# A change to a kernel

A Trainium2 kernel in raw Bass. Each change is traced through the code before it is run; then its result is given, and at the end why.

## The inputs

From the reference program:

~~~python
kernel_name = 'mk_conv_attn_hybrid_d2_conv_nchw384_r2_262ab9'
~~~

The reference program's inputs, by name, type and shape:

~~~text
x: float32 [32, 192, 32, 32]
L0_conv_w_qkv: float32 [576, 192]
L0_conv_b_qkv: float32 [576]
L0_conv_temperature: float32 [8, 1, 1]
L0_conv_w_proj: float32 [192, 192]
L0_conv_b_proj: float32 [192]
L1_attn_Wq: float32 [192, 192]
L1_attn_Wk: float32 [192, 192]
L1_attn_Wv: float32 [192, 192]
L1_ffn_W1: float32 [768, 192]
L1_ffn_b1: float32 [768]
L1_ffn_W2: float32 [192, 768]
L1_ffn_b2: float32 [192]
~~~

## The kernel

This version passes the check below. Parts that the changes do not touch are left out, as marked.

~~~python
from contextlib import ExitStack
import numpy as np
import concourse.bass as bass
from concourse import mybir
F32 = mybir.dt.float32
F16 = mybir.dt.float16
BF16 = mybir.dt.bfloat16
ALU = mybir.AluOpType
ACT = mybir.ActivationFunctionType
AX = mybir.AxisListType
RMAX = bass.bass_isa.ReduceOp.max
RADD = bass.bass_isa.ReduceOp.add
P = 128
C = 192
CH = C // 2
NTOK = 1024
TT = NTOK // P
XH = 8
XD = C // XH
NH = 6
D = C // NH
HID = 4 * C
MH = HID // P
NGROUPS = 5
LN_EPS = 1e-5
Q_EPS = 1e-5
QB = 128.0
NORM_EPS2 = 1e-24
MASKED = -1e30
WTOP = 16.0
UNITS = NH * TT
TRIPLES = UNITS // 3
CHUNKS = [(n, c0, min(4, (n % 24) // 3 + 1 - c0)) for n in range(UNITS) for c0 in range(0, (n % 24) // 3 + 1, 4)]
PT_PER = len(CHUNKS) // 2
LAST_SLOT = 3 * (TRIPLES - 1) + 7
STEPS = ["xt0", "xt1", "xt2", "xt3", "g0", "g1", "wg0", "wg1", "na", "u", "mt", "t0", "t1", "t2", "t3",
         "z0", "z1", "z2", "z3", "qk0", "qk1", "qk2", "qk3", "qk4", "qk5", "v0", "v1", "v2", "v3"]
FREES = {"wg0": 2, "wg1": 2, "mt": 2}
FRONT_STEPS = len(STEPS)
FRONT_FREES = sum(FREES.get(s, 1) for s in STEPS)
def freed(step):
    return sum(FREES.get(s, 1) for s in STEPS[:STEPS.index(step) + 1])
SLOTS = {"xt0": 0, "xt1": 1, "xt2": 2, "xt3": 3, "g0a": 4, "g0": 5, "g1a": 6, "g1": 7, "wg0": 9, "wg1": 10,
         "na": 12, "u": 18, "mt": 20, "t0": 22, "t1": 23, "t2": 24, "t3": 25, "z0": 32, "z1": 33, "z2": 34,
         "z3": 35, "qk0": 36, "qk1": 37, "qk2": 38, "qk3": 39, "qk4": 40, "qk5": 41, "v0": 42, "v1": 43,
         "v2": 44, "v3": 45}
SMALL_SLOTS = {"norms": 13, "logits": 14, "xexp": 15, "attn": 16, "ln_stats": 26, "ln_norm": 29, "ln_lo": 30}
def hybrid_kernel(nc, x, wa, wb, wv, wpt, bp, temp, w3, w1, b1, w2, b2, out):
    B = x.shape[0]
    GS = B // NGROUPS
    assert GS % 2 == 0 and B - NGROUPS * GS == 2
    ctx = ExitStack()
    with ctx:
        def sb(name, shape, dt=F32):
            return ctx.enter_context(nc.sbuf_tensor(name, shape, dt))
        def sem(name):
            return ctx.enter_context(nc.semaphore(name))
        ident = sb("ident", [P, P])
        ident16 = sb("ident16", [P, P], F16)
# ... lines 60 to 64 left out
        WT = sb("WT", [CH + 1, 2, 2 * C])
        WV = sb("WV", [CH, 2, C + 1])
        WPT = sb("WPT", [CH, 2, C])
        IADD = sb("IADD", [CH + 1, 2, C])
# ... lines 69 to 75 left out
        B2 = sb("B2", [P, 2, C])
        sc = sb("sc", [P, 64])
        X = sb("X", [CH + 1, 2, NTOK])
        XT = sb("XT", [P, TT, C + 1])
        Z = XT[:, :, 0:C]
        zt = sb("zt", [P, 3, NTOK], F16)
        small = zt[:, :, :].rearrange("p a b -> p (a b)").bitcast(F32)
        G = small[0:CH + 1, 0:2 * (C + 1)].rearrange("p (a b) -> p a b", a=2)
        TK = small[0:CH + 1, 386:386 + 2 * C].rearrange("p (a b) -> p a b", a=2)
        U = small[0:CH, 770:770 + 2 * C].rearrange("p (a b) -> p a b", a=2)
        LOG = small[0:CH, 1154:1154 + 2 * CH].rearrange("p (a b) -> p a b", a=2)
        ATT = sb("ATT", [CH, 2, CH])
        NK = sb("NK", [CH, C + 2])
        MT = sb("MT", [CH + 1, 2, C])
        hi_z = sb("hi_z", [P, 3 * NTOK], F16)
        QKH = hi_z[:, :].rearrange("p (a b) -> p a b", a=3)
        zcat = hi_z[:, :].rearrange("p (a b) -> p a b", a=TT)
        PROD = hi_z[0:CH + 1, :].bitcast(F32)[:, 0:4 * C].rearrange("p (a b) -> p a b", a=2)
        T0 = sb("T0", [P, 2, TT, C])
        QS0 = sb("QS0", [P, NH, NTOK], F16)
        KS0 = sb("KS0", [P, NH, NTOK], F16)
        V0 = sb("V0", [P, TT, C])
        odd = sb("odd", [P, GS * 3 * NTOK if GS * 3 * NTOK > 18432 else 18432], F16)
        QS1 = odd[:, 0:6144].rearrange("p (a b) -> p a b", a=NH)
        KS1 = odd[:, 6144:12288].rearrange("p (a b) -> p a b", a=NH)
        QKL = odd[:, 12288:15360].rearrange("p (a b) -> p a b", a=3)
        V1 = odd[:, 15360:18432].bitcast(F32).rearrange("p (a b) -> p a b", a=TT)
        QS, KS, V = [QS0, QS1], [KS0, KS1], [V0, V1]
# ... lines 104 to 108 left out
        PS = work[:, 0:2048].rearrange("p (a b) -> p a b", a=2)
        PTS = work[:, 2048:6144].rearrange("p (a b) -> p a b", a=4)
        H = work[:, :].rearrange("p (h m n) -> p h m n", h=2, m=MH)
        JUNK = work[:, 0:2048].rearrange("p (a b) -> p a b", a=4)
        OS = work[0:CH, 0:2048].rearrange("p (h c n) -> p h c n", h=2, c=2)
        OT = work[:, 2048:2048 + 2 * 4 * C].rearrange("p (h n) -> p h n", h=2)
# ... lines 115 to 122 left out
        scratch = T1[:, :, :, :].rearrange("p a b c -> p (a b c)")
        W3f = sb("W3f", [P, 3, 3 * C]) if GS < 6 else scratch[:, 0:1728].rearrange("p (a b) -> p a b", a=3)
        W1f = sb("W1f", [P, 3, HID]) if GS < 6 else scratch[:, 1728:4032].rearrange("p (a b) -> p a b", a=3)
        W1c = sb("W1c", [P, 3, HID]) if GS < 6 else scratch[:, 4032:6336].rearrange("p (a b) -> p a b", a=3)
        W2f = sb("W2f", [P, MH, C]) if GS < 6 else scratch[:, 6336:7488].rearrange("p (a b) -> p a b", a=MH)
        W2c = sb("W2c", [P, MH, C]) if GS < 6 else scratch[:, 7488:8640].rearrange("p (a b) -> p a b", a=MH)
        amax, wscale, vback = sc[:, 0:3], sc[:, 3:6], sc[:, 6:7]
        qkback, qkprod = sc[:, 7:8], sc[:, 8:9]
        sum1, sum2 = sc[:, 10:15], sc[:, 15:20]
        run1, run2, gam1, gam2 = sc[:, 20:21], sc[:, 21:22], sc[:, 22:23], sc[:, 23:24]
        ge, gr, r1, c1 = sc[:, 24:25], sc[:, 25:26], sc[:, 26:27], sc[:, 27:28]
        ge2, gr2, r2, c2, c2n = sc[:, 28:29], sc[:, 29:30], sc[:, 30:31], sc[:, 31:32], sc[:, 32:33]
        clip_hi, clip_lo, rb1 = sc[:, 33:39], sc[:, 39:45], sc[:, 45:51]
        rqt = sc[0:CH, 51:53]
        xmax, xsum = sc[0:CH, 53:55], sc[0:CH, 55:57]
        rsum3 = sc[:, 57:60]
        xrec = sc[0:CH, 60:62]
        half = sc[:, 62:63]
        S = ctx.enter_context(nc.psum_tensor("S", [P, 2, 1024], F32))
        PT = [ctx.enter_context(nc.psum_tensor(f"PT{i}", [P, 512], F32)) for i in range(2)]
        OUT = ctx.enter_context(nc.psum_tensor("OUT", [P, 512], F32))
        FR = ctx.enter_context(nc.psum_tensor("FR", [P, 512], F32))
        Y = [S[:, i // 2, 512 * (i % 2):512 * (i % 2) + 512] for i in range(4)]
        ZP = [FR, OUT]
# ... lines 147 to 152 left out
        x_in = sem("x_in")
        front_full = sem("front_full")
        front_free = sem("front_free")
        norm2_made = sem("norm2_made")
        rnorm_made = sem("rnorm_made")
        xsoft = sem("xsoft")
        xexp_made = sem("xexp_made")
        ln_step = sem("ln_step")
        rstd_made = sem("rstd_made")
        zlo_made = sem("zlo_made")
        qkhi_made = sem("qkhi_made")
        qklo_made = sem("qklo_made")
        stacked = sem("stacked")
        scores_full = sem("scores_full")
        max_made = sem("max_made")
        exp_made = sem("exp_made")
        probs_read = sem("probs_read")
        pt_full = [sem(f"pt_full{i}") for i in range(2)]
        pt_free = [sem(f"pt_free{i}") for i in range(2)]
        pv_made = sem("pv_made")
        oT_made = sem("oT_made")
        o_back = sem("o_back")
        t1_step = sem("t1_step")
        ln2_step = sem("ln2_step")
        rstd2_made = sem("rstd2_made")
# ... lines 178 to 198 left out
        def groups(e, body, tail):
            with e.Fori(0, NGROUPS) as g:
                with e.Fori(0, GS // 2) as p:
                    body(e.snap(g * (GS // 2) + p), p)
                tail(g)
        LAST = NGROUPS * GS // 2
        def after(pair, u, per, n):
            return pair * (2 * per) + (u * per + n)
        def front_of(slot, run, parts):
            for name, at in parts:
                if at == slot:
                    run(name)
        def alone(e):
            e.sem_inc(passed, 1)
        block = ctx.enter_context(nc.Block())
        @block.sync
        def _(sp):
            for dst, src in ((WT[0:CH + 1, 0, :], wa), (WT[0:CH, 1, :], wb), (WV[:, :, :], wv), (WPT[:, :, :], wpt),
                             (tempc[:, :], temp), (W3f[:, :, :], w3), (W1f[:, :, :], w1), (B1[:, :], b1),
                             (W2f[:, :, :], w2), (B2[:, :, :], b2)):
                sp.dma_start(dst, src).then_inc(w_in, 16)
            sp.wait_ge(cst_made, 11)
            sp.dma_start(IADD[CH:CH + 1, 0, :], bp).then_inc(bias_in, 16)
            def load_x(b):
                sp.dma_start(X[0:CH, :, :], x[b].rearrange("(c p) n -> p c n", p=CH)).then_inc(x_in, 16)
            def front(pair, u, more):
                if more:
                    sp.wait_ge(front_full, after(pair, u, FRONT_STEPS, STEPS.index("t3") + 1))
                    load_x(pair * 2 + (u + 1))
                for m in range(3):
                    sp.wait_ge(qklo_made, after(pair, u, 6, 2 * m + 2))
                    for r in range(4):
                        i = 4 * m + r
                        stack = (QS if i < NH else KS)[u % 2]
                        srcs = (QKH, QKL, QKH, QKL) if i < NH else (QKH, QKH, QKL, QKL)
                        for part in range(4):
                            sp.dma_start(stack[32 * part:32 * part + 32, i % NH, :],
                                         srcs[part][32 * r:32 * r + 32, m, :]).then_inc(stacked, 16)
            def store(b, hf, n):
                sp.wait_ge(os_made, n)
                sp.dma_start(out[b].rearrange("(c p) n -> p c n", p=CH)[:, :, 512 * hf:512 * hf + 512],
                             OS[:, hf, :, :]).then_inc(stored, 16)
            sp.sem_inc(stored, 16)
            load_x(0)
            front(0, 0, True)
            def pair_body(pair, p):
                for u in range(2):
                    front(pair, u + 1, True)
            def group_tail(g):
                with sp.Fori(0, GS) as b:
                    for hf in range(2):
                        store(g * GS + b, hf, g * (2 * GS) + b * 2 + (hf + 1))
            groups(sp, pair_body, group_tail)
            front(LAST, 1, False)
            for u in range(2):
                for hf in range(2):
                    store(2 * LAST + u, hf, 4 * LAST + 2 * u + hf + 1)
            sp.wait_ge(stored, 16 * (2 * B + 1))
        @block.gpsimd
        def _(pool):
# ... lines 259 to 280 left out
            pool.wait_ge(prep, 3)
            pool.partition_all_reduce(amax, sc[:, 33:36], P, RMAX).then_inc(prep_all, 1)
            pool.wait_ge(prep, 3 + 2 * NGROUPS)
            pool.partition_all_reduce(sc[:, 10:20], sc[:, 36:46], P, RADD).then_inc(prep_all, 1)
            pool.wait_ge(prep, 3 + 2 * NGROUPS + 3)
            pool.tensor_tensor(qkback, qkprod, half, ALU.pow).then_inc(prep_all, 1)
            def front(pair, u):
                pool.wait_ge(norm2_made, after(pair, u, 1, 1))
                pool.tensor_tensor(NK[:, :], NK[:, :], halfneg[0:CH, :], ALU.pow).then_inc(rnorm_made, 1)
                pool.wait_ge(ln_step, after(pair, u, 25, 16))
                pool.tensor_tensor(rstd[:, :], mv[:, :, 1], epst[:, :], ALU.add).then_inc(rstd_made, 1)
                pool.wait_ge(rstd_made, after(pair, u, 2, 1))
                pool.tensor_tensor(rstd[:, :], rstd[:, :], halfneg[:, 0:TT], ALU.pow).then_inc(rstd_made, 1)
                pool.wait_ge(ln_step, after(pair, u, 25, 25))
                pool.tensor_tensor(zcat[:, :, C:2 * C], Z, zcat[:, :, 0:C], ALU.subtract).then_inc(zlo_made, 1)
            front(0, 0)
            def pair_body(pair, p):
                for u in range(2):
                    front(pair, u + 1)
            def group_tail(g):
                with pool.Fori(0, GS) as b:
                    ab = pool.snap(g * GS + b)
                    pool.wait_ge(ln2_step, ab * 25 + 16)
                    pool.tensor_tensor(rstd[:, :], mv[:, :, 1], epst[:, :], ALU.add).then_inc(rstd2_made, 1)
                    pool.wait_ge(rstd2_made, ab * 2 + 1)
                    pool.tensor_tensor(rstd[:, :], rstd[:, :], halfneg[:, 0:TT], ALU.pow).then_inc(rstd2_made, 1)
                    pool.wait_ge(ln2_step, ab * 25 + 25)
                    pool.tensor_tensor(zcat[:, :, C:2 * C], Z, zcat[:, :, 0:C], ALU.subtract).then_inc(z2lo_made, 1)
                pool.wait_ge(max1_step, (g + 1) * (GS * 14 + 1))
                alone(pool)
                pool.partition_all_reduce(gam1, run1, P, RMAX).then_inc(gam1_made, 1)
                pool.wait_ge(max2_step, (g + 1) * (GS * 2 + 1))
                alone(pool)
                pool.partition_all_reduce(gam2, run2, P, RMAX).then_inc(gam2_made, 1)
# ... lines 315 to 317 left out
        def _(pe):
# ... lines 319 to 323 left out
            def front_part(name, pair, u):
# ... lines 325 to 363 left out
                elif name == "u":
                    pe.wait_ge(xsoft, after(pair, u, 8, 8))
                    for j in range(2):
                        last = mm(FR[0:CH, C * j:C * j + C], ATT[:, j, :], WPT[:, j, :], start=True, stop=True)
                elif name == "mt":
                    for c, c0, m in ((0, 0, CH + 1), (1, CH + 1, CH)):
                        for j in range(2):
# ... lines 371 to 378 left out
                elif name[0] == "z":
# ... lines 380 to 382 left out
                    last = turn_z(FR, k)
                elif name.startswith("qk"):
                    i = int(name[2:])
                    m, hf = i // 2, i % 2
                    for j in range(3):
                        for w in (W3h, W3l):
                            last = mm(FR[:, :], w[:, j, P * m:P * m + P], zt[:, j, 512 * hf:512 * hf + 512],
                                      start=(j == 0 and w is W3h), stop=(j == 2 and w is W3l))
                else:
                    k = int(name[1:])
                    for t in range(2):
                        for j in range(3):
                            for w in (W3h, W3l):
                                last = mm(FR[:, C * t:C * t + C], zt[:, j, (2 * k + t) * P:(2 * k + t + 1) * P],
                                          w[:, j, 2 * C:3 * C], start=(j == 0 and w is W3h),
                                          stop=(j == 2 and w is W3l))
                last.then_inc(front_full, 1)
            def turn_z(bank, k):
                v = bank[:, :].bitcast(F16).rearrange("p (j n) -> p j n", j=4)
                for t in range(2):
                    for j in range(3):
                        last = tr(v[:, j, P * t:P * t + P], zcat[:, 2 * k + t, P * j:P * j + P], ident16[:, :])
                return last
            pe.sem_inc(ot_full, 1)
            for name in SLOTS:
                front_part(name, 0, 0)
            def attention(pair, u, with_front):
                f = u % 2
                pe.wait_ge(stacked, after(pair, u, 48 * 16, 48 * 16))
                pe.wait_ge(front_free, after(pair, u, FRONT_FREES, FRONT_FREES))
                for n in range(LAST_SLOT + 1):
                    if n < UNITS:
                        h, qt = 3 * (n // 24) + n % 3, (n % 24) // 3
                        if n >= 2:
                            pe.wait_ge(exp_made, after(pair, u, UNITS, n - 1))
                        q = QS[f][:, h, P * qt:P * qt + P]
                        w = P * (qt + 1)
                        for c0 in range(0, w, 512):
                            c1_ = min(w, c0 + 512)
                            diag = c1_ == w
                            last = mm(S[:, n % 2, c0:c1_], q, KS[f][:, h, c0:c1_], start=True, stop=not diag)
                        last = mm(S[:, n % 2, w - P:w], identb[:, :], causal[:, :], start=False, stop=True)
                        last.then_inc(scores_full, 1)
                    m = n - 2
                    if 0 <= m < UNITS:
                        pe.wait_ge(exp_made, after(pair, u, UNITS, m + 1))
                        mine = [(i, c) for i, c in enumerate(CHUNKS) if c[0] == m]
                        for i, (_, c0, k) in mine:
                            if i >= 2:
                                pe.wait_ge(pt_free[i % 2], after(pair, u, PT_PER, i // 2))
                            for j in range(k):
                                last = tr(PT[i % 2][:, P * j:P * j + P], PS[:, m % 2, P * (c0 + j):P * (c0 + j) + P],
                                          ident[:, :])
                            last.then_inc(pt_full[i % 2], 1)
                        pe.wait_ge(pt_full[mine[-1][0] % 2], after(pair, u, PT_PER, mine[-1][0] // 2 + 1))
                        pe.sem_inc(probs_read, 1)
                    if n % 3 == 2 and n >= 5 and (n - 5) // 3 < TRIPLES:
                        k = (n - 5) // 3
                        done = [i for i, c in enumerate(CHUNKS) if c[0] <= 3 * k + 2]
                        for b in range(2):
                            pe.wait_ge(pt_free[b], after(pair, u, PT_PER, sum(i % 2 == b for i in done)))
                        if k >= 1:
                            pe.wait_ge(t1_step, after(pair, u, 3 * TRIPLES, 3 * (k - 1) + 2))
                        qt = (3 * k % 24) // 3
                        for j in range(qt + 1):
                            for hh in range(3):
                                h = 3 * (k // 8) + hh
                                last = mm(OUT[32 * hh:32 * hh + 32, 0:P],
                                          V[f][:, j, D * h:D * h + D], PTS[:, (3 * k + hh) % 4, P * j:P * j + P],
                                          start=(j == 0), stop=(j == qt), tile_position=(0, 32 * hh))
                        last.then_inc(pv_made, 1)
                    if n % 3 == 1 and n >= 7 and (n - 7) // 3 < TRIPLES:
                        k = (n - 7) // 3
                        pe.wait_ge(oT_made, after(pair, u, TRIPLES, k + 1))
                        tr(OUT[:, 256:256 + CH], oT[:, k % 2, :], ident[0:CH, 0:CH]).then_inc(o_back, 1)
                    if with_front:
                        front_of(n, lambda name: front_part(name, pair, u + 1), SLOTS.items())
            def ffn1(rhs, bank, i):
                for j in range(3):
                    last = mm(bank, W1b[:, j, P * (i % 6):P * (i % 6) + P], rhs[:, j, :],
                              start=(j == 0), stop=(j == 2))
                return last
            def turn_out(src, hf):
                for c in range(2):
                    for t in range(4):
                        o = 512 * c + P * t
                        last = tr(S[0:CH, hf, o:o + P], src(t, c), ident[:, :])
                return last
            def pair_body(pair, p):
                for u in range(2):
                    attention(pair, u, True)
            def group_tail(g):
                nb = g + 1
                pe.wait_ge(t1_step, nb * (GS * 3 * TRIPLES))
                pe.wait_ge(front_free, nb * (GS * FRONT_FREES) + FRONT_FREES)
                pe.wait_ge(stacked, nb * (GS * 48 * 16) + 48 * 16)
                alone(pe)
                with pe.Fori(0, GS) as b:
                    ab = pe.snap(g * GS + b)
                    pe.wait_ge(z2lo_made, ab + 1)
                    for k in range(4):
                        if k >= 2:
                            pe.wait_ge(z2t_made, ab * 4 + (k - 1))
                        turn_z(ZP[k % 2], k).then_inc(z2t_full, 1)
                    for i in range(12):
                        if i % 6 == 0:
                            pe.wait_ge(z2t_made, ab * 4 + (2 + 2 * (i // 6)))
                        if i >= 4:
                            pe.wait_ge(abs_made, ab * 12 + (i - 3))
                        ffn1(Z2[:, b, i // 6], Y[i % 4], i).then_inc(y1_full, 1)
                pe.wait_ge(abs_made, nb * (GS * 12))
                alone(pe)
                with pe.Fori(0, GS) as b:
                    ab = pe.snap(g * GS + b)
                    for i in range(12):
                        if i >= 4:
                            pe.wait_ge(clip_made, ab * 12 + (i - 3))
                        ffn1(Z2[:, b, i // 6], Y[i % 4], i).then_inc(y_full, 1)
                    for tp in range(4):
                        hf = tp // 2
                        pe.wait_ge(gelu_made, ab * 12 + 6 * (hf + 1))
                        if tp >= 2:
                            pe.wait_ge(y2_made, ab * 4 + (tp - 1))
                        for t in range(2):
                            o = P * (2 * (tp % 2) + t)
                            for m in range(MH):
                                last = mm(PT[tp % 2][:, C * t:C * t + C], H[:, hf, m, o:o + P], W2b[:, m, :],
                                          start=(m == 0), stop=(m == MH - 1))
                        last.then_inc(y2_full, 1)
                with pe.Fori(0, GS) as b:
                    ab = pe.snap(g * GS + b)
                    for hf in range(2):
                        pe.wait_ge(o_step, ab * 4 + (2 * hf + 2))
                        if hf == 1:
                            pe.wait_ge(os_made, ab * 2 + 1)
                        turn_out(lambda t, c: OT[:, hf, C * t + CH * c:C * t + CH * c + CH], hf).then_inc(ot_full, 1)
                pe.wait_ge(os_made, nb * (2 * GS))
            groups(pe, pair_body, group_tail)
            attention(LAST, 0, True)
# ... lines 522 to 529 left out
        def _(act):
            A = nc.scalar.activation
            act.wait_ge(w_ready, 1)
            def front_part(name, pair, u):
                f = u % 2
                if name in ("g0a", "g1a", "na"):
                    return
                if name == "xexp":
                    act.wait_ge(xsoft, after(pair, u, 8, 5))
                    for j in range(2):
                        A(ATT[:, j, :], LOG[:, j, :], ACT.Exp, bias=xmax[:, j:j + 1],
                          accum_out=xsum[:, j:j + 1]).then_inc(xexp_made, 1)
                    return
                if name not in STEPS or name == "mt":
                    return
                act.wait_ge(front_full, after(pair, u, FRONT_STEPS, STEPS.index(name) + 1))
                if name.startswith("xt"):
                    k = int(name[2:])
                    o = A(XT[:, 2 * k:2 * k + 2, :], FR[:, 0:2 * (C + 1)].rearrange("p (t c) -> p t c", t=2), ACT.Copy)
                elif name in ("g0", "g1"):
                    c, m = int(name[1]), CH + 1 - int(name[1])
                    o = A(G[0:m, c, :], FR[0:m, 0:C + 1], ACT.Copy)
                elif name in ("wg0", "wg1"):
                    c, m = int(name[2]), CH + 1 - int(name[2])
                    act.wait_ge(front_free, after(pair, u, FRONT_FREES, freed(name) - 1))
                    o = A(TK[0:m, c, :], FR[0:m, C:2 * C], ACT.Copy)
                elif name == "u":
                    o = A(U[:, :, :], FR[0:CH, 0:2 * C].rearrange("p (a b) -> p a b", a=2), ACT.Copy)
                elif name[0] == "t":
                    k = int(name[1:])
                    o = A(T0[:, f, 2 * k:2 * k + 2, :], FR[:, 0:2 * C].rearrange("p (a b) -> p a b", a=2), ACT.Copy)
                elif name[0] == "z":
                    k = int(name[1:])
                    v = FR[:, :].bitcast(F16).rearrange("p (j n) -> p j n", j=4)
                    o = A(zt[:, :, 256 * k:256 * k + 256], v[:, 0:3, :], ACT.Copy)
                elif name.startswith("qk"):
                    i = int(name[2:])
                    A(QKH[:, i // 2, 512 * (i % 2):512 * (i % 2) + 512], FR[:, :], ACT.Copy,
                      scale=qkback).then_inc(qkhi_made, 1)
                    return
                else:
                    k = int(name[1:])
                    o = A(V[f][:, 2 * k:2 * k + 2, :], FR[:, 0:2 * C].rearrange("p (a b) -> p a b", a=2), ACT.Copy,
                          scale=vback)
                o.then_inc(front_free, 1)
# ... lines 575 to 578 left out
            def attention(pair, u, with_front):
                for n in range(LAST_SLOT + 1):
                    if n < UNITS:
                        act.wait_ge(max_made, after(pair, u, UNITS, n + 1))
                        if n >= 2:
                            act.wait_ge(probs_read, after(pair, u, UNITS, n - 1))
                        w = P * ((n % 24) // 3 + 1)
                        A(PS[:, n % 2, 0:w], S[:, n % 2, 0:w], ACT.Exp, bias=nmax[:, n:n + 1],
                          accum_out=rowsum[:, n:n + 1]).then_inc(exp_made, 1)
                    m = n - 2
                    for i, (m_, c0, k) in enumerate(CHUNKS):
                        if m_ == m and i % 4 == 3:
                            pt_copy(act, A, pair, u, i)
                    if n % 3 == 0 and n >= 6 and (n - 6) // 3 < TRIPLES:
                        k = (n - 6) // 3
                        act.wait_ge(pv_made, after(pair, u, TRIPLES, k + 1))
                        if k >= 2:
                            act.wait_ge(o_back, after(pair, u, TRIPLES, k - 1))
                        A(oT[:, k % 2, :], OUT[0:CH, 0:P], ACT.Copy).then_inc(oT_made, 1)
                    if with_front:
                        front_of(n, lambda name: front_part(name, pair, u + 1), order)
            def pt_copy(eng, copy, pair, u, i):
                m, c0, k = CHUNKS[i]
                eng.wait_ge(pt_full[i % 2], after(pair, u, PT_PER, i // 2 + 1))
                if m >= 4:
                    eng.wait_ge(pv_made, after(pair, u, TRIPLES, (m - 4) // 3 + 1))
                copy(PTS[:, m % 4, P * c0:P * (c0 + k)], PT[i % 2][:, 0:P * k], ACT.Copy).then_inc(pt_free[i % 2], 1)
            def put_out(hf, full):
                act.wait_ge(ot_full, full)
                A(OS[:, hf, :, :], S[0:CH, hf, :].rearrange("p (c n) -> p c n", c=2), ACT.Copy).then_inc(os_made, 1)
            def pair_body(pair, p):
                for u in range(2):
                    attention(pair, u, True)
            def group_tail(g):
                with act.Fori(0, GS) as b:
                    ab = act.snap(g * GS + b)
                    for i in range(12):
                        act.wait_ge(y1_full, ab * 12 + (i + 1))
                        if i >= 4:
                            act.wait_ge(max1_step, ab * 14 + g + (i - 3 + 1))
                        A(JUNK[:, i % 4, :], Y[i % 4], ACT.Abs, bias=B1[:, i % 6:i % 6 + 1]).then_inc(abs_made, 1)
                act.wait_ge(quant1_step, (g + 1) * 7)
                with act.Fori(0, GS) as b:
                    ab = act.snap(g * GS + b)
                    for i in range(12):
                        act.wait_ge(clip_made, ab * 12 + (i + 1))
                        h = H[:, i // 6, i % 6, :]
                        A(h, h, ACT.Gelu, bias=rb1[:, i % 6:i % 6 + 1], scale=r1).then_inc(gelu_made, 1)
                with act.Fori(0, GS) as b:
                    ab = act.snap(g * GS + b)
                    for hf in range(2):
                        if hf == 0:
                            act.wait_ge(stored, ab * 32 + 16)
                        put_out(hf, ab * 2 + (hf + 2))
                act.wait_ge(stored, (g + 1) * (GS * 32) + 16)
            groups(act, pair_body, group_tail)
            attention(LAST, 0, True)
            attention(LAST, 1, False)
            for u in range(2):
                act.wait_ge(stored, 16 * (4 * LAST + 2 * u + 1))
                for hf in range(2):
                    put_out(hf, 4 * LAST + 2 * u + hf + 2)
        @block.vector
        def _(dve):
            v = nc.vector
            dve.wait_ge(w_in, 16 * 10)
            for i in range(3):
                v.tensor_reduce(sc[:, 33 + i:34 + i], W3f[:, :, C * i:C * i + C], AX.XY, ALU.max,
                                apply_absolute_value=True).then_inc(prep, 1)
            g1 = HID // NGROUPS
            g2 = C // NGROUPS
            for g in range(NGROUPS):
                v.tensor_reduce(sc[:, 36 + g:37 + g], W1f[:, :, g1 * g:g1 * g + g1], AX.XY, ALU.add).then_inc(prep, 1)
            for g in range(NGROUPS):
                v.tensor_reduce(sc[:, 41 + g:42 + g], W2f[:, :, g2 * g:g2 * g + g2], AX.XY, ALU.add).then_inc(prep, 1)
            chain = [3 + 2 * NGROUPS]
            def link(ins):
                chain[0] += 1
                ins.then_inc(prep, 1)
                dve.wait_ge(prep, chain[0])
            dve.wait_ge(prep_all, 1)
            v.memset(half, 0.5).then_inc(prep, 1)
            chain[0] += 1
            v.tensor_scalar(amax, amax, 1e-18, None, ALU.max).then_inc(prep, 1)
            chain[0] += 1
            dve.wait_ge(prep, chain[0])
            link(v.tensor_scalar(qkprod, amax[:, 0:1], amax[:, 1:2], 1.0 / (WTOP * WTOP * float(np.sqrt(C))),
                                 ALU.mult, ALU.mult))
            link(v.reciprocal(wscale, amax))
            link(v.tensor_scalar(wscale, wscale, WTOP, None, ALU.mult))
            link(v.tensor_scalar(vback, amax[:, 2:3], 1.0 / WTOP, None, ALU.mult))
            for i in range(3):
                link(v.tensor_scalar(W3f[:, :, C * i:C * i + C], W3f[:, :, C * i:C * i + C], wscale[:, i:i + 1], None,
                                     ALU.mult))
            link(v.tensor_copy(W3h[:, :, :], W3f[:, :, :]))
            link(v.tensor_tensor(W3l[:, :, :], W3f[:, :, :], W3h[:, :, :], ALU.subtract))
            dve.wait_ge(prep_all, 2)
            link(v.tensor_scalar(sum1, sum1, 1.0 / (2 * g1 * C), None, ALU.mult))
            link(v.tensor_scalar(sum2, sum2, 1.0 / (g2 * HID), None, ALU.mult))
            link(v.memset(W1b[:, :, :], 0.0))
            link(v.memset(W2b[:, :, :], 0.0))
            for wf, wc, wbin, gs, means in ((W1f, W1c, W1b, g1, sum1), (W2f, W2c, W2b, g2, sum2)):
                for g in range(NGROUPS):
                    cols = slice(gs * g, gs * g + gs)
                    link(v.tensor_scalar(wc[:, :, cols], wf[:, :, cols], means[:, g:g + 1], None, ALU.is_lt))
                    link(v.scalar_tensor_tensor(out=wbin[:, :, cols], in0=wf[:, :, cols], scalar=means[:, g:g + 1],
                                                in1=wc[:, :, cols], op0=ALU.is_gt, op1=ALU.subtract))
            dve.wait_ge(prep_all, 3)
            dve.wait_ge(cst_made, 14)
            dve.wait_ge(bias_in, 16)
            v.memset(X[CH:CH + 1, 0, :], 1.0).then_inc(w_ready, 1)
            def layer_norm(src, step, step_base, rs_sem, rs_value, part):
                if part == "stats":
                    for t in range(TT):
                        v.bn_stats(stats[:, t, :], src(t)).then_inc(step, 1)
                    for t in range(TT):
                        dve.wait_ge(step, step_base + (t + 1))
                        alone(dve)
                        v.bn_aggr(mv[:, t, :], stats[:, t, :]).then_inc(step, 1)
                else:
                    dve.wait_ge(rs_sem, rs_value)
                    for t in range(TT):
                        v.tensor_scalar(Z[:, t, :], src(t), mv[:, t, 0:1], rstd[:, t:t + 1], ALU.subtract,
                                        ALU.mult).then_inc(step, 1)
                    dve.wait_ge(step, step_base + 24)
                    v.tensor_copy(zcat[:, :, 0:C], Z).then_inc(step, 1)
            def front_part(name, pair, u):
                f = u % 2
                if name in ("wg0", "wg1"):
                    c, m = int(name[2]), CH + 1 - int(name[2])
                    dve.wait_ge(front_full, after(pair, u, FRONT_STEPS, STEPS.index(name) + 1))
                    v.tensor_tensor(PROD[0:m, c, :], FR[0:m, 0:2 * C], WT[0:m, c, :], ALU.mult).then_inc(front_free, 1)
                elif name == "norms":
                    dve.wait_ge(front_full, after(pair, u, FRONT_STEPS, STEPS.index("na") + 1))
                    v.tensor_scalar(NK[:, :], FR[0:CH, 0:C + 2], NORM_EPS2, None, ALU.max).then_inc(norm2_made, 1)
                elif name == "logits":
                    dve.wait_ge(rnorm_made, after(pair, u, 1, 1))
                    v.tensor_tensor(rqt, NK[:, C:C + 2], tempc[:, :], ALU.mult).then_inc(xsoft, 1)
                    dve.wait_ge(xsoft, after(pair, u, 8, 1))
                    for j in range(2):
                        o = v.scalar_tensor_tensor(out=LOG[:, j, :], in0=FR[0:CH, 256 + CH * j:256 + CH * j + CH],
                                                   scalar=rqt[:, j:j + 1], in1=NK[:, CH * j:CH * j + CH],
                                                   op0=ALU.mult, op1=ALU.mult).then_inc(xsoft, 1)
                    dve.wait_ge(xsoft, after(pair, u, 8, 3))
                    dve.sem_inc(front_free, 1)
                    v.tensor_tensor(LOG, LOG, blockmask[:, :, :], ALU.add).then_inc(xsoft, 1)
                    dve.wait_ge(xsoft, after(pair, u, 8, 4))
                    v.tensor_reduce(xmax, LOG, AX.X, ALU.max, negate=True).then_inc(xsoft, 1)
                elif name == "attn":
                    dve.wait_ge(xexp_made, after(pair, u, 2, 2))
                    v.reciprocal(xrec, xsum).then_inc(xsoft, 1)
                    dve.wait_ge(xsoft, after(pair, u, 8, 6))
                    for j in range(2):
                        v.tensor_scalar(ATT[:, j, :], ATT[:, j, :], xrec[:, j:j + 1], None,
                                        ALU.mult).then_inc(xsoft, 1)
                elif name == "mt":
                    dve.wait_ge(front_full, after(pair, u, FRONT_STEPS, STEPS.index("mt") + 1))
                    for c in range(2):
                        m = CH + 1 - c
                        v.tensor_tensor(MT[0:m, c, :], FR[0:m, C * c:C * c + C], IADD[0:m, c, :],
                                        ALU.add).then_inc(front_free, 1)
                elif name in ("ln_stats", "ln_norm"):
                    if name == "ln_stats":
                        dve.wait_ge(front_free, after(pair, u, FRONT_FREES, freed("t3")))
                    layer_norm(lambda t: T0[:, f, t, :], ln_step, after(pair, u, 25, 0), rstd_made,
                               after(pair, u, 2, 2), name[3:])
                elif name.startswith("qk"):
                    i = int(name[2:])
                    dve.wait_ge(qkhi_made, after(pair, u, 6, i + 1))
                    cols = slice(512 * (i % 2), 512 * (i % 2) + 512)
                    v.scalar_tensor_tensor(out=QKL[:, i // 2, cols], in0=FR[:, :], scalar=qkback,
                                           in1=QKH[:, i // 2, cols], op0=ALU.mult,
                                           op1=ALU.subtract).then_inc(qklo_made, 1)
                    dve.wait_ge(qklo_made, after(pair, u, 6, i + 1))
                    dve.sem_inc(front_free, 1)
            order = list(SLOTS.items()) + [a for a in SMALL_SLOTS.items() if a[0] not in ("xexp", "ln_lo")]
            order.sort(key=lambda a: a[1])
            for name, _ in order:
                front_part(name, 0, 0)
            def attention(pair, u, with_front, slot):
                f = u % 2
                for n in range(LAST_SLOT + 1):
                    if n < UNITS:
                        dve.wait_ge(scores_full, after(pair, u, UNITS, n + 1))
                        w = P * ((n % 24) // 3 + 1)
                        v.tensor_reduce(nmax[:, n:n + 1], S[:, n % 2, 0:w], AX.X, ALU.max,
                                        negate=True).then_inc(max_made, 1)
                    for i, (m, c0, k) in enumerate(CHUNKS):
                        if m == n - 2 and i % 4 != 3:
                            dve.wait_ge(pt_full[i % 2], after(pair, u, PT_PER, i // 2 + 1))
                            if m >= 4:
                                dve.wait_ge(pv_made, after(pair, u, TRIPLES, (m - 4) // 3 + 1))
                            v.tensor_copy(PTS[:, m % 4, P * c0:P * (c0 + k)],
                                          PT[i % 2][:, 0:P * k]).then_inc(pt_free[i % 2], 1)
                    if n % 3 == 1 and n >= 7 and (n - 7) // 3 < TRIPLES:
                        k = (n - 7) // 3
                        base = after(pair, u, 3 * TRIPLES, 3 * k)
                        dve.wait_ge(o_back, after(pair, u, TRIPLES, k + 1))
                        v.reciprocal(rsum3, rowsum[:, 3 * k:3 * k + 3]).then_inc(t1_step, 1)
                        dve.wait_ge(t1_step, base + 1)
                        v.tensor_tensor(fin[:, :].rearrange("p (h d) -> p h d", h=3),
                                        OUT[:, 256:256 + CH].rearrange("p (h d) -> p h d", h=3),
                                        rsum3[:, 0:3].unsqueeze(2).broadcast_to([P, 3, D]), ALU.mult).then_inc(t1_step, 1)
                        dve.wait_ge(t1_step, base + 2)
                        qt, cols = k % 8, slice(CH * (k // 8), CH * (k // 8) + CH)
                        v.tensor_tensor(T1[:, slot, qt, cols], fin[:, :], T0[:, f, qt, cols],
                                        ALU.add).then_inc(t1_step, 1)
                    if with_front:
                        front_of(n, lambda name: front_part(name, pair, u + 1), order)
            def pair_body(pair, p):
                for u in range(2):
                    attention(pair, u, True, p * 2 + u)
            def group_tail(g):
                nb = g + 1
                dve.wait_ge(stacked, nb * (GS * 48 * 16) + 48 * 16)
                v.memset(run1, 0.0).then_inc(max1_step, 1)
                with dve.Fori(0, GS) as b:
                    ab = dve.snap(g * GS + b)
                    for part in ("stats", "norm"):
                        layer_norm(lambda t: T1[:, b, t, :], ln2_step, ab * 25, rstd2_made, ab * 2 + 2, part)
                    for k in range(4):
                        dve.wait_ge(z2t_full, ab * 4 + (k + 1))
                        zv = ZP[k % 2][:, :].bitcast(F16).rearrange("p (j n) -> p j n", j=4)
                        v.tensor_scalar(Z2[:, b, k // 2, :, 256 * (k % 2):256 * (k % 2) + 256], zv[:, 0:3, :], 1.0,
                                        None, ALU.mult).then_inc(z2t_made, 1)
                    base = ab * 14 + (g + 1)
                    for i in range(12):
                        dve.wait_ge(abs_made, ab * 12 + (i + 1))
                        v.tensor_reduce(gm[:, i:i + 1], JUNK[:, i % 4, :], AX.X, ALU.max).then_inc(max1_step, 1)
                    dve.wait_ge(max1_step, base + 12)
                    v.tensor_reduce(gm[:, 12:13], gm[:, 0:12], AX.X, ALU.max).then_inc(max1_step, 1)
                    dve.wait_ge(max1_step, base + 13)
                    v.tensor_tensor(run1, run1, gm[:, 12:13], ALU.max).then_inc(max1_step, 1)
                dve.wait_ge(gam1_made, nb)
                q0 = g * 7
                v.tensor_scalar(ge, gam1, Q_EPS, None, ALU.add).then_inc(quant1_step, 1)
                dve.wait_ge(quant1_step, q0 + 1)
                v.reciprocal(gr, ge).then_inc(quant1_step, 1)
                v.tensor_scalar(c1, ge, (QB - Q_EPS) / QB, None, ALU.mult).then_inc(quant1_step, 1)
                dve.wait_ge(quant1_step, q0 + 2)
                v.tensor_scalar(r1, gr, QB, None, ALU.mult).then_inc(quant1_step, 1)
                dve.wait_ge(quant1_step, q0 + 4)
                v.tensor_scalar(clip_hi, B1[:, :], -1.0, c1, ALU.mult, ALU.add).then_inc(quant1_step, 1)
                v.tensor_scalar(clip_lo, B1[:, :], -1.0, c1, ALU.mult, ALU.subtract).then_inc(quant1_step, 1)
                v.tensor_scalar(rb1, B1[:, :], r1, None, ALU.mult).then_inc(quant1_step, 1)
                dve.wait_ge(quant1_step, q0 + 7)
                v.memset(run2, 0.0).then_inc(max2_step, 1)
                with dve.Fori(0, GS) as b:
                    ab = dve.snap(g * GS + b)
                    for i in range(12):
                        dve.wait_ge(y_full, ab * 12 + (i + 1))
                        v.tensor_scalar(H[:, i // 6, i % 6, :], Y[i % 4], clip_hi[:, i % 6:i % 6 + 1],
                                        clip_lo[:, i % 6:i % 6 + 1], ALU.min, ALU.max).then_inc(clip_made, 1)
                    for tp in range(4):
                        dve.wait_ge(y2_full, ab * 4 + (tp + 1))
# ... lines 834 to 838 left out
                    alone(dve)
                    v.tensor_reduce(gm[:, 13:14], Y2[:, b], AX.XY, ALU.max,
                                    apply_absolute_value=True).then_inc(max2_step, 1)
                    dve.wait_ge(max2_step, base + 1)
                    v.tensor_tensor(run2, run2, gm[:, 13:14], ALU.max).then_inc(max2_step, 1)
                dve.wait_ge(gam2_made, nb)
                q0 = g * 5
                v.tensor_scalar(ge2, gam2, Q_EPS, None, ALU.add).then_inc(quant2_step, 1)
                dve.wait_ge(quant2_step, q0 + 1)
                v.reciprocal(gr2, ge2).then_inc(quant2_step, 1)
                v.tensor_scalar(c2, ge2, (QB - Q_EPS) / QB, None, ALU.mult).then_inc(quant2_step, 1)
                v.tensor_scalar(c2n, ge2, -(QB - Q_EPS) / QB, None, ALU.mult).then_inc(quant2_step, 1)
                dve.wait_ge(quant2_step, q0 + 4)
                v.tensor_scalar(r2, gr2, QB, None, ALU.mult).then_inc(quant2_step, 1)
                dve.wait_ge(quant2_step, q0 + 5)
                alone(dve)
                with dve.Fori(0, GS) as b:
                    ab = dve.snap(g * GS + b)
                    for hf in range(2):
                        dve.wait_ge(ot_full, ab * 2 + 1)
                        v.tensor_scalar(OT[:, hf, :], Y2[:, b, hf, :], c2, c2n, ALU.min, ALU.max).then_inc(o_step, 1)
                        dve.wait_ge(o_step, ab * 4 + (2 * hf + 1))
                        v.scalar_tensor_tensor(out=OT[:, hf, :], in0=OT[:, hf, :], scalar=r2, in1=T1H[:, b, hf, :],
                                               op0=ALU.mult, op1=ALU.add).then_inc(o_step, 1)
            groups(dve, pair_body, group_tail)
            attention(LAST, 0, True, 0)
            attention(LAST, 1, False, 1)
def kernel(x, L0_conv_w_qkv, L0_conv_b_qkv, L0_conv_temperature, L0_conv_w_proj, L0_conv_b_proj, L1_attn_Wq,
           L1_attn_Wk, L1_attn_Wv, L1_ffn_W1, L1_ffn_b1, L1_ffn_W2, L1_ffn_b2):
    import concourse.bacc as bacc
    from concourse.bass_utils import run_bass_kernel_spmd as run
    (x, wqkv, bqkv, temp, wp, bp, wq, wk, wv, w1, b1, w2, b2) = [np.asarray(a) for a in (
        x, L0_conv_w_qkv, L0_conv_b_qkv, L0_conv_temperature, L0_conv_w_proj, L0_conv_b_proj, L1_attn_Wq,
        L1_attn_Wk, L1_attn_Wv, L1_ffn_W1, L1_ffn_b1, L1_ffn_W2, L1_ffn_b2)]
    B = x.shape[0]
    wt = wqkv.T
    stack = lambda a: np.concatenate([a, a], 0).reshape(3, P, -1).transpose(1, 0, 2)
    v_rows, v_bias = wqkv[2 * C:3 * C], bqkv[2 * C:3 * C][:, None]
    arrays = {
        "x": x.reshape(B, C, NTOK),
        "wa": np.concatenate([wt[0:CH, 0:2 * C], bqkv[None, 0:2 * C]], 0),
        "wb": wt[CH:C, 0:2 * C],
        "wv": np.concatenate([v_rows[:, 0:CH], v_bias, v_rows[:, CH:C]], 1).reshape(2, CH, C + 1).transpose(1, 0, 2),
        "wpt": wp.T.reshape(2, CH, C).transpose(1, 0, 2),
        "bp": bp[None, :],
        "temp": np.repeat(temp.reshape(XH), XD).reshape(2, CH).T,
        "w3": stack(np.concatenate([wq, wk, wv], 1)),
        "w1": stack(w1.T),
        "b1": b1.reshape(MH, P).T,
        "w2": w2.T.reshape(MH, P, C).transpose(1, 0, 2),
        "b2": np.broadcast_to(b2, (P, 2, C)),
    }
    arrays = {f"in_{k}": np.ascontiguousarray(a) for k, a in arrays.items()}
    nc = bacc.Bacc("TRN2", target_bir_lowering=False, num_devices=1)
    args = [nc.dram_tensor(k, a.shape, F32, kind="ExternalInput").ap() for k, a in arrays.items()]
    out = nc.dram_tensor("out_y", (B, C, NTOK), F32, kind="ExternalOutput").ap()
    hybrid_kernel(nc, *args, out)
    r = run(nc, [arrays], core_ids=[0])
    return r.results[0]["out_y"].reshape(x.shape)
~~~

## The check

Each version is built for the chip and then run in the instruction-level simulator with its race detector on. The run must end, and the outputs must be finite and agree with the reference within bounds. A version can fail by a data race, a semaphore race, a deadlock, NaN or inf, wrong values, a read of memory that it has not written, or a refusal by the build. The simulator fills memory that was never written with NaN and refuses most reads of bytes that still belong to an earlier tile.

## Change 1, to the kernel above

~~~diff
--- before.py
+++ after.py
@@ -32,6 +32,7 @@
 TRIPLES = UNITS // 3
 CHUNKS = [(n, c0, min(4, (n % 24) // 3 + 1 - c0)) for n in range(UNITS) for c0 in range(0, (n % 24) // 3 + 1, 4)]
 PT_PER = len(CHUNKS) // 2
+STACKS = 8 * 16
 LAST_SLOT = 3 * (TRIPLES - 1) + 7
 STEPS = ["xt0", "xt1", "xt2", "xt3", "g0", "g1", "wg0", "wg1", "na", "u", "mt", "t0", "t1", "t2", "t3",
          "z0", "z1", "z2", "z3", "qk0", "qk1", "qk2", "qk3", "qk4", "qk5", "v0", "v1", "v2", "v3"]
@@ -41,10 +42,10 @@
 def freed(step):
     return sum(FREES.get(s, 1) for s in STEPS[:STEPS.index(step) + 1])
 SLOTS = {"xt0": 0, "xt1": 1, "xt2": 2, "xt3": 3, "g0a": 4, "g0": 5, "g1a": 6, "g1": 7, "wg0": 9, "wg1": 10,
-         "na": 12, "u": 18, "mt": 20, "t0": 22, "t1": 23, "t2": 24, "t3": 25, "z0": 32, "z1": 33, "z2": 34,
-         "z3": 35, "qk0": 36, "qk1": 37, "qk2": 38, "qk3": 39, "qk4": 40, "qk5": 41, "v0": 42, "v1": 43,
-         "v2": 44, "v3": 45}
-SMALL_SLOTS = {"norms": 13, "logits": 14, "xexp": 15, "attn": 16, "ln_stats": 26, "ln_norm": 29, "ln_lo": 30}
+         "na": 11, "u": 16, "mt": 17, "t0": 18, "t1": 19, "t2": 20, "t3": 21, "z0": 27, "z1": 28, "z2": 29,
+         "z3": 30, "qk0": 31, "qk1": 32, "qk2": 33, "qk3": 34, "qk4": 35, "qk5": 36, "v0": 37, "v1": 38,
+         "v2": 39, "v3": 40}
+SMALL_SLOTS = {"norms": 12, "logits": 13, "xexp": 14, "attn": 15, "ln_stats": 22, "ln_norm": 24}
 def hybrid_kernel(nc, x, wa, wb, wv, wpt, bp, temp, w3, w1, b1, w2, b2, out):
     B = x.shape[0]
     GS = B // NGROUPS
@@ -162,7 +163,7 @@
         zlo_made = sem("zlo_made")
         qkhi_made = sem("qkhi_made")
         qklo_made = sem("qklo_made")
-        stacked = sem("stacked")
+        stacked = [sem(f"stacked{i}") for i in range(2)]
         scores_full = sem("scores_full")
         max_made = sem("max_made")
         exp_made = sem("exp_made")
@@ -225,15 +226,12 @@
                 if more:
                     sp.wait_ge(front_full, after(pair, u, FRONT_STEPS, STEPS.index("t3") + 1))
                     load_x(pair * 2 + (u + 1))
-                for m in range(3):
-                    sp.wait_ge(qklo_made, after(pair, u, 6, 2 * m + 2))
-                    for r in range(4):
-                        i = 4 * m + r
-                        stack = (QS if i < NH else KS)[u % 2]
-                        srcs = (QKH, QKL, QKH, QKL) if i < NH else (QKH, QKH, QKL, QKL)
+                sp.wait_ge(qklo_made, after(pair, u, 6, 6))
+                for grp in range(2):
+                    for r, stack, srcs in ((grp, QS, (QKH, QKL, QKH, QKL)), (2 + grp, KS, (QKH, QKH, QKL, QKL))):
                         for part in range(4):
-                            sp.dma_start(stack[32 * part:32 * part + 32, i % NH, :],
-                                         srcs[part][32 * r:32 * r + 32, m, :]).then_inc(stacked, 16)
+                            sp.dma_start(stack[u % 2][32 * part:32 * part + 32, 3 * grp:3 * grp + 3, :],
+                                         srcs[part][32 * r:32 * r + 32, :, :]).then_inc(stacked[grp], 16)
             def store(b, hf, n):
                 sp.wait_ge(os_made, n)
                 sp.dma_start(out[b].rearrange("(c p) n -> p c n", p=CH)[:, :, 512 * hf:512 * hf + 512],
@@ -408,11 +406,12 @@
                 front_part(name, 0, 0)
             def attention(pair, u, with_front):
                 f = u % 2
-                pe.wait_ge(stacked, after(pair, u, 48 * 16, 48 * 16))
                 pe.wait_ge(front_free, after(pair, u, FRONT_FREES, FRONT_FREES))
                 for n in range(LAST_SLOT + 1):
                     if n < UNITS:
                         h, qt = 3 * (n // 24) + n % 3, (n % 24) // 3
+                        if n % 24 == 0:
+                            pe.wait_ge(stacked[n // 24], after(pair, u, STACKS, STACKS))
                         if n >= 2:
                             pe.wait_ge(exp_made, after(pair, u, UNITS, n - 1))
                         q = QS[f][:, h, P * qt:P * qt + P]
@@ -475,7 +474,8 @@
                 nb = g + 1
                 pe.wait_ge(t1_step, nb * (GS * 3 * TRIPLES))
                 pe.wait_ge(front_free, nb * (GS * FRONT_FREES) + FRONT_FREES)
-                pe.wait_ge(stacked, nb * (GS * 48 * 16) + 48 * 16)
+                for st in stacked:
+                    pe.wait_ge(st, nb * (GS * STACKS) + STACKS)
                 alone(pe)
                 with pe.Fori(0, GS) as b:
                     ab = pe.snap(g * GS + b)
@@ -642,8 +642,10 @@
         def _(dve):
             v = nc.vector
             dve.wait_ge(w_in, 16 * 10)
-            for i in range(3):
-                v.tensor_reduce(sc[:, 33 + i:34 + i], W3f[:, :, C * i:C * i + C], AX.XY, ALU.max,
+            qk = W3f[:, :, 0:2 * C].rearrange("p j (m s d) -> p j m s d", m=3, s=2)
+            kinds = (qk[:, :, :, 0, :], qk[:, :, :, 1, :], W3f[:, :, 2 * C:3 * C])
+            for i, w in enumerate(kinds):
+                v.tensor_reduce(sc[:, 33 + i:34 + i], w, AX.XY if i == 2 else AX.XYZ, ALU.max,
                                 apply_absolute_value=True).then_inc(prep, 1)
             g1 = HID // NGROUPS
             g2 = C // NGROUPS
@@ -667,9 +669,8 @@
             link(v.reciprocal(wscale, amax))
             link(v.tensor_scalar(wscale, wscale, WTOP, None, ALU.mult))
             link(v.tensor_scalar(vback, amax[:, 2:3], 1.0 / WTOP, None, ALU.mult))
-            for i in range(3):
-                link(v.tensor_scalar(W3f[:, :, C * i:C * i + C], W3f[:, :, C * i:C * i + C], wscale[:, i:i + 1], None,
-                                     ALU.mult))
+            for i, w in enumerate(kinds):
+                link(v.tensor_scalar(w, w, wscale[:, i:i + 1], None, ALU.mult))
             link(v.tensor_copy(W3h[:, :, :], W3f[:, :, :]))
             link(v.tensor_tensor(W3l[:, :, :], W3f[:, :, :], W3h[:, :, :], ALU.subtract))
             dve.wait_ge(prep_all, 2)
@@ -706,6 +707,9 @@
                 f = u % 2
                 if name in ("wg0", "wg1"):
                     c, m = int(name[2]), CH + 1 - int(name[2])
+                    if name == "wg0" and u:
+                        for st in stacked:
+                            dve.wait_ge(st, after(pair, u, STACKS, 0))
                     dve.wait_ge(front_full, after(pair, u, FRONT_STEPS, STEPS.index(name) + 1))
                     v.tensor_tensor(PROD[0:m, c, :], FR[0:m, 0:2 * C], WT[0:m, c, :], ALU.mult).then_inc(front_free, 1)
                 elif name == "norms":
@@ -751,7 +755,7 @@
                                            op1=ALU.subtract).then_inc(qklo_made, 1)
                     dve.wait_ge(qklo_made, after(pair, u, 6, i + 1))
                     dve.sem_inc(front_free, 1)
-            order = list(SLOTS.items()) + [a for a in SMALL_SLOTS.items() if a[0] not in ("xexp", "ln_lo")]
+            order = list(SLOTS.items()) + [a for a in SMALL_SLOTS.items() if a[0] != "xexp"]
             order.sort(key=lambda a: a[1])
             for name, _ in order:
                 front_part(name, 0, 0)
@@ -790,7 +794,8 @@
                     attention(pair, u, True, p * 2 + u)
             def group_tail(g):
                 nb = g + 1
-                dve.wait_ge(stacked, nb * (GS * 48 * 16) + 48 * 16)
+                for st in stacked:
+                    dve.wait_ge(st, nb * (GS * STACKS) + STACKS)
                 v.memset(run1, 0.0).then_inc(max1_step, 1)
                 with dve.Fori(0, GS) as b:
                     ab = dve.snap(g * GS + b)
@@ -882,7 +887,8 @@
         "wpt": wp.T.reshape(2, CH, C).transpose(1, 0, 2),
         "bp": bp[None, :],
         "temp": np.repeat(temp.reshape(XH), XD).reshape(2, CH).T,
-        "w3": stack(np.concatenate([wq, wk, wv], 1)),
+        "w3": stack(np.concatenate([w[:, D * h:D * h + D] for m in range(3) for w in (wq, wk) for h in (m, 3 + m)]
+                                   + [wv], 1)),
         "w1": stack(w1.T),
         "b1": b1.reshape(MH, P).T,
         "w2": w2.T.reshape(MH, P, C).transpose(1, 0, 2),
~~~

### Trace

1. Hunks, in order.
   - `STACKS = 8 * 16` is a new constant.
   - `SLOTS` and `SMALL_SLOTS` move the front steps from `na` on to earlier slots, and `ln_lo` goes.
   - `stacked` becomes two semaphores.
   - SP's `front` waits once for six `qklo_made`, then issues 16 DMAs of three heads each from QKH/QKL in place of 48.
   - PE's `attention` waits on `stacked[n // 24]` at n = 0 and n = 24.
   - PE's `group_tail` waits on both semaphores.
   - DVE prep takes q, k and v through strided views of W3f, for the reduction and for the scaling.
   - DVE `wg0` gains two waits when `u` is nonzero.
   - The DVE `order` filter loses `ln_lo`.
   - DVE's `group_tail` waits on both semaphores.
   - The host orders the w3 columns by (m, q/k, head m or 3+m).

2. Column layout. Block m (128 columns) is now wq head m, wq head 3+m, wk head m, wk head 3+m, 32 columns each. The `qk{i}` matmul takes `w[:, j, P * m:P * m + P]`, so QKH[:, m, :] holds rows 0-31 = q head m, 32-63 = q head 3+m, 64-95 = k head m, 96-127 = k head 3+m. SP with grp = 0 takes r = 0 into QS heads 0:3 and r = 2 into KS heads 0:3. With grp = 1 it takes r = 1 and r = 3 into heads 3:6. Middle dim m lands on head 3*grp + m, which agrees with the columns. The part order (H,L,H,L for q; H,H,L,L for k) is the old one, so the four products hh, lh, hl, ll still sum over the 128 contraction rows.

3. DMA shapes. The destination `[32, 3, 1024]` slices QS or KS; the source `[32, 3, 1024]` slices QKH (a view of hi_z) or QKL. Dim 0 alone steps partitions, both sides are fp16 and there is no cast, so the SP queue may carry them. Sizes match.

4. Prep views. `W3f[:, :, 0:2 * C]` is [128, 3, 384], and 384 = 3*2*64, so (m s d) splits it evenly. s = 0 gives columns 128m..128m+63, both q heads; s = 1 gives both k heads. Each view is [128, 3, 3, 64]: a partition dim and three free dims with steps 576, 128 and 1. `AX.XYZ` reduces all three into one column of `sc`. Is that a legal operand? Four dims in all fit the 4-D operand layout the Trainium skill describes, though the text shown does not print the builder's list of axis names. amax[0] is still q, amax[1] k and amax[2] v, so `wscale`, `qkprod` and `vback` keep their meaning. The three in-place `tensor_scalar` calls are still each passed through `link`, and `W3h` follows after the wait. Together the views cover all 576 columns once.

5. Semaphore counts. Per unit and group, 2 stacks * 4 parts = 8 DMAs of 16 = 128 = STACKS. Pair 0, u 0: PE waits for 128. Pair 0, u 1: 256. Pair 1, u 0: 1*256 + 128 = 384, three units. At the tail of group g, (g+1)*GS + 1 units have been stacked, and the wait is `nb * (GS * STACKS) + STACKS`. The counts agree.

6. Can a later unit's increments meet an earlier wait? The Trainium skill warns that DMAs in flight together on one semaphore can fill a count early. The 16 DMAs of unit u+1 are issued after `qklo_made` of its `qk5`, which needs PE's `qk0` at slot 31. PE reaches slot 31 after passing `stacked[0]` at n = 0 and `stacked[1]` at n = 24 of unit u. DVE's own wait is at slot 9, before it makes any `qklo_made` for u+1. Every wait is therefore for the whole issued total; no mixing.

7. Do PE's reads follow the writes? `h = 3 * (n // 24) + n % 3`: n = 0..23 gives heads 0..2, written by grp 0 under `stacked[0]`; n = 24..47 gives heads 3..5 under `stacked[1]`. At n = 24 the new wait precedes the matmul reading head 3. Ordered.

8. The removed wait: formerly nothing in attention u's interleaved front ran on PE until all 48 DMAs had landed. Now grp 1 may still be reading QKH/QKL during n = 0..23. Which writers touch hi_z or QKL in that time?
   - PROD is hi_z, first written by DVE `wg0` at slot 9. `front_part(name, pair, u + 1)` gets u = 1 or 2, so `after(pair, u, STACKS, 0)` is pair*256+128 or pair*256+256, exactly the units stacked so far. Both semaphores are waited on before the `tensor_tensor` into PROD.
   - `wg1` and the zcat copy in `ln_norm` come later on DVE. Pool's zcat low half waits `ln_step` 25, made after them.
   - ACT's QKH write waits front_full for `qk0` (PE slot 31, past n = 24). DVE's QKL write follows its own slot 9.
   - u = 0 is only the first front, with no earlier DMA to clear.
   So the overwrite hazard created by the split is closed by `dve.wait_ge(st, after(pair, u, STACKS, 0))`.

9. Group tail: Z2, whose declaration is left out, and zcat are written after DVE's two waits for the next unit's stacks. PE waits for both too. Pool's zcat write waits `ln2_step`, made after DVE's wait.

10. Destination reuse: unit u+1 stacks into QS/KS[(u+1)%2], last read by attention u-1. SP waits for DVE's `qk5` at slot 36 of attention u, and that needs PE matmuls in order after attention u-1. Safe.

11. Slot order. Chain: PE `na` 11, DVE `norms` 12, `logits` 13, ACT `xexp` 14, DVE `attn` 15, PE `u` 16, `mt` 17, t0..t3 18-21, DVE `ln_stats` 22, `ln_norm` 24, PE z0 27 to v3 40, all below LAST_SLOT = 52. Does any step wait on one at a later slot? Each consumer's slot is at or after its producer's. `logits` needs Pool after `norms`; `ln_norm` needs Pool after `ln_stats`; Pool has no slots and takes these in that order.

12. Deadlock between attention and front. DVE or ACT at slot s needs `scores_full` s+1 and `pt_full` of m = s-2, which PE issues at iteration s before its front part. `pv_made` for (m-4)//3+1 comes from PE iteration at most s-1. DVE at n = 10 waits `o_back` 2, issued by PE at n = 10 before `wg1`. PE at slot 11 then waits on slot 10's work only. The new DVE wait at slot 9 is on DMAs SP issued during the previous attention. SP's wait on `t3` of the next front follows those issues in its program. No cycle.

13. Earlier T0 writes: ACT writes T0[:, f'] at slot 18, last read by DVE at the end of attention u-1. PE at n = 8 waits `t1_step` for k = 0 of attention u, which counts past every earlier T1 addition, and ACT's t0 waits on PE's slot 18. Ordered. zt is overwritten at z0 after PE's `mt` has read U, by the same front_full chain. X is reloaded after `t3` as before.

14. `ln_lo`: DVE's filter drops the name, and the low half is done by Pool without slots. ACT's `order`, the z waits in PE's `front_part` and some tail lines are left out, and nothing is inferred from them.

15. Weighing: no fault is met in the printed lines. The riskiest new access is the write of PROD at slot 9 over QKH while grp 1 may be in flight; the two `stacked` waits in DVE's `wg0` close it. The remaining doubt is the four-dim reduction and the omitted lines. The forecast is that the version passes.

Verdict before the run: it passes the check (chance of passing: 88 in 100).

### Result

The version passed the check.

## Why change 1 passed

A near version failed with a data race:

~~~text
RaceCondition: Single-core race (core 0)
WRITE(hi_z) without proper synchronization with prior op READ(hi_z) that updates stacked1 to 48, but this WRITE only waited on stacked1 >= 0. The prior op is SDMA packets on HWDGE queue of SP (qSPDynamicHW) engines 0,1,2,3,4,5,6,7,8,9,10,11,12,13,14,15 (#23 on engine 0).
Prior Instruction I-79 :  SP DMACopy out=[dt.float16@QS0_set+396288:[[6144, 32], [1, 3072]]] in=[dt.float16@hi_z_set+98304:[[3072, 32], [1, 3072]]] queue=qSPDynamicHW mode=Copy oob_is_err=True cce_op=AluOpType.bypass single_packet=False ant_dge_precooked=False  update:S[stacked1]+=16
[cut]
~~~

From that version to this one:

~~~diff
--- before.py
+++ after.py
@@ -708,4 +708,7 @@
                 if name in ("wg0", "wg1"):
                     c, m = int(name[2]), CH + 1 - int(name[2])
+                    if name == "wg0" and u:
+                        for st in stacked:
+                            dve.wait_ge(st, after(pair, u, STACKS, 0))
                     dve.wait_ge(front_full, after(pair, u, FRONT_STEPS, STEPS.index(name) + 1))
                     v.tensor_tensor(PROD[0:m, c, :], FR[0:m, 0:2 * C], WT[0:m, c, :], ALU.mult).then_inc(front_free, 1)
~~~

The easiest break was the reuse of `hi_z`. QKH and PROD are both views of it. In the old kernel PE's `attention` began with `pe.wait_ge(stacked, after(pair, u, 48 * 16, 48 * 16))`, so no `wg0` product reached DVE until every stacking DMA had finished reading QKH.

The change waits per head group: PE passes `stacked[0]` at n = 0 but `stacked[1]` only at n = 24, while `wg0` stays at slot 9. `front_full` therefore no longer covers the second group's reads. The added `dve.wait_ge(st, after(pair, u, STACKS, 0))` does: for the first overlapped front it demands 128 on both semaphores.

The near version lacks just those lines. Its message gives a hi_z write that had "only waited on stacked1 >= 0", against the DMA raising `stacked1` to 48. That is group 1's third DMA. Source offset 98304 = 32 * 3072 is r = 1, and destination 396288 = 64 * 6144 + 3072 is part 2, head 3, so it reads QKH. The writer is cut off; likely it is DVE's `wg0` product into PROD.

The rule, from the Trainium skill: only a DMA's full semaphore count shows that it is done.

The trace in hindsight. The forecast was right. Step 8 decided it: it named the wait that the split removed, the PROD write at slot 9, and the line that closes it, and its values pair*256+128 and pair*256+256 recount correctly. The near run confirms that risk. No conclusion is false, but step 12 is loose: in the first attention the DMAs that DVE waits for at slot 9 come from SP's `front(0, 0)`, before any attention. The run settles step 4's doubt whether the build takes the four-dim `AX.XYZ` reduction, and step 12's deadlock question. Step 11 leaned on parts that step 14 lists as not printed, ACT's `order` and PE's z waits; the pass settles those for the simulator only. Chip behaviour was not run.

To carry over. When one early wait for all DMAs is split into later per-group waits, list the writers of the DMAs' source buffer that the old wait held back through another engine, and check that each is now ordered, by its own wait or through another engine's, after every group's DMAs.
